# A change to a kernel

A Trainium2 kernel in raw Bass. Each change is traced through the code before it is run; then its result is given, and at the end why.

## The inputs

From the reference program:

~~~python
kernel_name = 'mk_gnn_resnorm_d2_gnn_r8_a703b8'
~~~

The reference program's inputs, by name, type and shape:

~~~text
x: float32 [6250, 160]
src: int32 [200000]
dst: int32 [200000]
edge_attr_16: float32 [200000, 16]
edge_attr_32: float32 [200000, 32]
edge_attr_4: float32 [200000, 4]
node_vec1: float32 [6250, 1]
L0_gnn_W1: float32 [64, 8, 64]
L0_gnn_W2: float32 [32, 8, 64]
L0_gnn_W3: float32 [64, 8, 32]
L0_gnn_W4: float32 [32, 8, 32]
L0_gnn_Wm: float32 [160, 160]
L0_gnn_bm: float32 [160]
L0_gnn_Wu: float32 [320, 160]
L0_gnn_bu: float32 [160]
L1_gnn_Wfc1: float32 [16, 64]
L1_gnn_Wfc2: float32 [64, 192]
L1_gnn_Wsc0: float32 [64, 64]
L1_gnn_Wsc1: float32 [32, 32]
L1_gnn_Wl1_0: float32 [64, 64]
L1_gnn_Wl1_1: float32 [32, 32]
L1_gnn_Wl2_s: float32 [96, 64]
L1_gnn_Wl2_v: float32 [96, 32]
L1_gnn_Wa: float32 [96, 1]
~~~

## The kernel

This version passes the check below. Parts that the changes do not touch are left out, as marked.

~~~python
import concourse.bass as bass
from concourse import mybir
from contextlib import ExitStack
import numpy as np
fp32 = mybir.dt.float32
bf16 = mybir.dt.bfloat16
i32 = mybir.dt.int32
ALU = mybir.AluOpType
ACT = mybir.ActivationFunctionType
AX = mybir.AxisListType
P = 128
N_NODES = 6250
# ... lines 13 to 15 left out
TILES = 1568
# ... lines 17 to 41 left out
QUAD = 4
QUADS = TILES // QUAD
# ... lines 44 to 54 left out
        self.step = SPAN // self.width
# ... lines 56 to 64 left out
    def sb(n, s, d=fp32):
        return ctx.enter_context(nc.sbuf_tensor(f"{stage}{g.name}_{n}", s, d))
    def sem(n):
        return nc.alloc_semaphore(name=f"{stage}{g.name}_{n}")
# ... lines 69 to 80 left out
    R.ones = sb("ones", [P, row])
# ... lines 82 to 92 left out
        R.ps_t, R.ps_eq, R.ps_g, R.ps_h, R.ps_s = banks
# ... lines 94 to 99 left out
    R.s_counted = sem("counted")
# ... lines 101 to 129 left out
        last = nc.vector.tensor_tensor(
            tile[:, par, :, :], R.digits[:, d, bass.ds(step * GROUPS, GROUPS)].unsqueeze(2).broadcast_to([P, GROUPS, size]),
            C["iota"][:, 0:size].unsqueeze(1).broadcast_to([P, GROUPS, size]), ALU.is_equal)
# ... lines 133 to 138 left out
        last = nc.tensor.matmul(R.ps_h[:, q, :, :], hi, lo, start=start and q == 0, stop=stop and q == Q - 1)
# ... lines 140 to 152 left out
        for par in range(2):
# ... lines 154 to 191 left out
        first = done[0]
        per_step = 2
        for par in range(2):
# ... lines 195 to 209 left out
        for par in range(2):
# ... lines 211 to 219 left out
        vb, ds = R.vb_row[:, 0:tiles], R.ds_row[:, :]
# ... lines 221 to 277 left out
        for par in range(2):
# ... lines 279 to 284 left out
        for par in range(2):
# ... lines 286 to 323 left out
        for par in range(2):
# ... lines 325 to 331 left out
    def step(s, first):
        act.wait_ge(R.s_hi_t_ps, s + 1)
        if not first:
            act.wait_ge(R.s_rank_ps, s)
        nc.scalar.copy(R.hi_t[:, :, :], R.ps_t[:, :, :]).then_inc(R.s_hi_t_ready, 1)
        nc.scalar.copy(R.hi_t32[:, :, :], R.ps_t[:, :, :]).then_inc(R.s_hi_t_ready, 1)
        for b in range(Q):
            act.wait_ge(R.s_eq_ps, s * Q + b + 1)
            nc.scalar.activation(R.earlier[:, 4 * b:4 * b + 4, :].rearrange("p (b q) n -> p b q n", q=Q), R.ps_eq[:, 2 * b:2 * b + 2, 0:Q, :], ACT.Relu).then_inc(R.s_earlier_ready, 1)
# ... lines 341 to 376 left out
        "iota": np.tile(np.arange(P, dtype=np.float32), (P, 1)),
# ... lines 378 to 399 left out
class Scatter:
    def __init__(self, ctx, nc, s_begun, name, width):
        self.name, self.width = name, width
        self.stage = ctx.enter_context(nc.sbuf_tensor(f"{name}_stage", [P, 2, CHUNK, width], fp32))
        self.place = ctx.enter_context(nc.sbuf_tensor(f"{name}_place", [P, 2, CHUNK], i32))
# ... lines 405 to 408 left out
def load_attributes(engine, S, parts, t, r, size=CHUNK):
    for dram, at in parts:
# ... lines 411 to 425 left out
        at = bass.ds(c * CHUNK, CHUNK)
# ... lines 427 to 442 left out
def load_rank_constants(nc, ctx, sem, A, ident, ident16, iota, first, stage=""):
    G0, G1 = A["groupings"]
    def sb(n, s, d=fp32):
        return ctx.enter_context(nc.sbuf_tensor(stage + n, s, d))
# ... lines 447 to 458 left out
    consts += [(ident, A["ident"]), (iota, A["iota"])] if first else [(not_earlier32, A["not_earlier"]), (tile_end, A["tile_end"])]
# ... lines 460 to 472 left out
    made = {"iota": iota16, "ident16": ident16[:, :], **{n: t[:, :] for n, t in sums.items()}, **{"visit_" + n: t for n, t in visit_no.items()}}
    return made if first else {**made, "own_group": own_group[:, :, :], "not_earlier": not_earlier[:, :], "tile_end": tile_end}
def gnn_kernel(nc, A, out, scratch):
    D0 = 160
    NS, NV = 64, 32
    VG = 4
# ... lines 479 to 488 left out
    with outer:
# ... lines 490 to 495 left out
        sb = sb_in(outer)
# ... lines 497 to 500 left out
        ident = sb("ident", [P, P])
        ident16 = sb("ident16", [P, P], bf16)
        iota = sb("iota", [P, P])
# ... lines 504 to 513 left out
        split_q = sb("split_q", [P, 2, QUADS])
        msgs = nc.dram_tensor("messages", (TRASH + PAD_TILES * P, MSG), fp32, kind="Internal").ap()
        W1_ = D0 + 1
        def edges_out_of_order(engine):
            return engine.value_load(out_of_order[0:1, 0:1], min_val=0, max_val=4 * SLOTS)
        with nc.cleanup_on_exit(), ExitStack() as ctx:
            sb, ps = sb_in(ctx), ps_in(ctx)
            def sem(n):
                return nc.alloc_semaphore(name=n)
# ... lines 523 to 532 left out
            with ExitStack() as pro:
                sb, ps = sb_in(pro), ps_in(pro)
                FULL, REST = TILES // P, TILES % P
# ... lines 536 to 546 left out
                first = sb("first", [P, BLOCKS])
# ... lines 548 to 552 left out
                before = sb("before", [P, P])
# ... lines 554 to 572 left out
                s_made, s_blank, s_dst, s_next, s_src_t, s_dst_t, s_first = (sem(n) for n in ("made", "blank", "dst", "next", "src_t", "dst_t", "first"))
# ... lines 574 to 784 left out
            with ExitStack() as main:
# ... lines 786 to 812 left out
                s_at, s_sel, s_xt_ps, s_y, s_ev = sem("at"), sem("sel"), sem("xt_ps"), sem("y"), sem("ev")
                s_mask, s_turn, s_attr = sem("mask"), sem("turn"), sem("attr")
                s_msg, s_mev, s_loc, s_place = sem("msg"), sem("mev"), sem("loc"), sem("place")
# ... lines 816 to 829 left out
                QB, QR = QUADS // P, QUADS % P
# ... lines 831 to 968 left out
                        def products(t, r):
                            n = t * 2 + r
                            for c, ready in ((S_, 8), (X_, YEV), (slice(NV + NS, D0), YEV)):
                                dve.wait_ge(s_ev, n * YEV + ready)
                                nc.vector.transpose(by_attr[:, r, :, c, :].rearrange("p k c h -> p c k h"), by_node[:, r, c, :]).then_inc(s_attr, 1)
# ... lines 974 to 1072 left out
                        def message(n, r, g):
                            act.wait_ge(s_msg, n * PAIRS0 + (PAIRS0 + g + 1))
                            nc.scalar.copy(stage[:, r, 2 * g:2 * g + 2, 0:D0], ps_m[g % BANKS][:, 0:2 * D0].rearrange("p (k c) -> p k c", k=2)).then_inc(s_mev, 1)
# ... lines 1076 to 1212 left out
            def sem(n):
                return nc.alloc_semaphore(name=n)
# ... lines 1215 to 1247 left out
                    def copy(w, r):
                        act.wait_ge(s_tp, w + 1)
                        nc.scalar.copy(acc_a[:, bass.ds(w * P, P)], ps_ta[r][:, 0:P]).then_inc(s_ta, 1)
# ... lines 1251 to 1264 left out
                    def add(t, u):
                        n = t * GROUP_UNROLL + u
                        k = dve.value_load(group_bucket[0:1, bass.ds(n, 1)], min_val=0, max_val=SRC_BUCKETS + 1)
                        dve.wait_ge(s_sum, n + (RINGZ + 1))
                        dve.wait_ge(s_add, n + BANKSZ)
                        at = bass.ds(k, 1)
                        nc.vector.tensor_tensor(acc[:, at, :], acc[:, at, :], ps_g[u % BANKSZ][:, 0:W1_].unsqueeze(1), ALU.add).then_inc(s_add, 1)
# ... lines 1272 to 1282 left out
                    def copy(w, r):
                        dve.wait_ge(s_tp, w + 1)
                        nc.vector.tensor_copy(acc_b[:, bass.ds(w * P, P)], ps_tb[r][0:NV + 1, 0:P]).then_inc(s_tb, 1)
# ... lines 1286 to 1314 left out
            def sem(n):
                return nc.alloc_semaphore(name="any_" + n)
# ... lines 1317 to 1357 left out
        with nc.cleanup_on_exit(), ExitStack() as ctx:
            sb, ps = sb_in(ctx, "z_"), ps_in(ctx, "z_")
            def sem(n):
                return nc.alloc_semaphore(name="z_" + n)
            RING = 2 * GPB0
            CX, CS, CY, CZ = 0, NV, NV + NS, P
# ... lines 1364 to 1385 left out
            ones = sb("ones", [P, 1])
            begun = sb("begun", [1, 8])
            ps_a = ps("ps_a", [P, 2, VG, 8 * 32])
# ... lines 1389 to 1485 left out
                        def products(t, h, g):
                            i, k = h * GPB0 + g, t * 2 + h
                            n = t * RING + i
                            if g == 0:
                                dve.wait_ge(s_o_ps, k + 1)
                            dve.wait_ge(s_rec[i // 2], (t + 1) * HALF)
                            nc.vector.tensor_tensor(rel[:, g % 2, :], rec[:, i, :, REC0 - 2].bitcast(i32), first_node[:, bass.ds(n * VG, VG)], ALU.subtract).then_inc(s_dve, 1)
                            dve.wait_ge(s_dve, n * 2 + first + 1)
                            oh = onehot[:, h, g * VG:(g + 1) * VG, :]
                            nc.vector.tensor_tensor(oh, iota[:, 0:8].unsqueeze(1).broadcast_to([P, VG, 8]),
                                                    rel[:, g % 2, :].unsqueeze(2).broadcast_to([P, VG, 8]), ALU.is_equal).then_inc(s_dve, 1)
                            dve.wait_ge(s_dve, n * 2 + first + 2)
                            dve.wait_ge(s_z, n + (RING - 1))
                            nc.vector.tensor_tensor(outer_p[:, g % 2, :, :, :], oh.unsqueeze(3).broadcast_to([P, VG, 8, 32]),
                                                    rec[:, i, :, 0:32].unsqueeze(2).broadcast_to([P, VG, 8, 32]), ALU.mult).then_inc(s_outer, 1)
# ... lines 1501 to 1640 left out
        with ExitStack() as ctx:
# ... lines 1642 to 1670 left out
            ps_f = [ps(f"ps_f{r}", [P, 512]) for r in range(2)]
# ... lines 1672 to 1680 left out
            s_f, s_fo, s_bo = sem("f"), sem("fo"), sem("bo")
            s_st = [sem(f"st{r}") for r in range(2)]
            s_w = sem("w")
            with nc.Block() as block:
# ... lines 1685 to 1791 left out
                def _(act):
# ... lines 1793 to 1798 left out
                    def products(t, r, first):
                        j = t * 2 + r
                        if not first:
                            act.wait_ge(s_st[r], t * 32)
                        act.wait_ge(s_f, j + 1)
                        nc.scalar.activation(f_out[:, r, :], ps_f[r][:, 0:D0], ACT.Copy, scale=vec[:, bass.ds(j, 1)]).then_inc(s_fo, 1)
# ... lines 1805 to 1824 left out
                def _(pe):
# ... lines 1826 to 1842 left out
                    def transposes(j, r, first):
# ... lines 1844 to 1847 left out
                        nc.tensor.transpose(ps_t[r][:, P:2 * P], x1[:, r, NV:D0], ident[:, :]).then_inc(s_t, 1)
                    def products(j, r, first):
                        if not first:
                            pe.wait_ge(s_fo, j - 1)
                            pe.wait_ge(s_bo, j - 1)
                        pe.wait_ge(s_x1t, j + 1)
                        for bank, c in ((ps_f[r], 0), (ps_s[r], D0)):
                            nc.tensor.matmul(bank[:, 0:D0], x1t[:, r, 0, :], wn_a[:, c:c + D0], start=True, stop=False)
                            last = nc.tensor.matmul(bank[:, 0:D0], x1t[:, r, 1, :], wn_b[:, c:c + D0], start=False, stop=True)
                        last.then_inc(s_f, 1)
# ... lines 1858 to 1877 left out
        with ExitStack() as ctx:
            sb, ps, sem = sb_in(ctx, "q_"), ps_in(ctx, "q_"), sem_in(ctx, "q_")
            AHEAD, BATCH = 4, 2 * QUAD
            RING = 2 * AHEAD
            PAIRS = BATCH // 2
            BATCHES = TILES // BATCH
            ROUNDS = BATCHES // AHEAD
# ... lines 1885 to 1891 stand in the diff
            in_last = sb("in_last", [P, 1])
            tile_slot = sb("tile_slot", [1, NODES_OUT], i32)
            counted = sb("counted", [P, 3], bf16)
            zero = sb("zero", [P, 1])
            a16 = sb("a16", [P, AHEAD, 2, QUAD * 16])
            a4 = sb("a4", [P, AHEAD, 2, QUAD * 4])
            index = sb("index", [P, AHEAD, BATCH], i32)
# ... lines 1899 to 1901 left out
            scal_t = sb("scal_t", [P, 2, P])
            hot_sum = sb("hot_sum", [P, AHEAD, 2, 32], bf16)
            hidden = sb("hidden", [P, 2, PAIRS, P])
            prod = sb("prod", [P, 2, BATCH, 2, D0])
            sums = sb("sums", [P, SLOTS_E + 1, W1_])
            full = sb("full", [P, 4, W1_])
            ta = sb("ta", [P, 4, 4, 32])
            tb = sb("tb", [P, 2, 4, 32])
            base = sb("base", [P, D0])
            made = sb("made", [P, OUT])
            gate = sb("gate", [P, 4])
            y = sb("y", [P, D0])
            stats = sb("stats", [P, 6])
            mean_var = sb("mean_var", [P, 2])
# ... lines 1916 to 1942 stand in the diff
            with nc.Block() as block:
                @block.sync
                def _(sp):
                    of16 = A["edge_attr_16"].rearrange("p t w -> (p t) w").rearrange("(j p v) w -> p j (v w)", p=P, v=QUAD)
                    of4 = A["edge_attr_4"].rearrange("p t w -> (p t) w").rearrange("(j p v) w -> p j (v w)", p=P, v=QUAD)
# ... lines 1948 to 1951 left out
                    def load_harmonics(t, h):
                        k = t * AHEAD + h
                        reached(sp, s_oh, k - AHEAD + 1)
                        sp.dma_start(a4[:, h, :, :], of4[:, bass.ds(k * 2, 2), :]).then_inc(s_a4[h], 16)
                    def load_base(i):
                        reached(sp, s_y, i)
# ... lines 1958 to 1961 left out
                    for h in range(AHEAD):
                        load_scalars(0, h)
# ... lines 1964 to 1970 stand in the diff
                    sp.dma_start(tile_slot[:, :], A["tile_slot"]).then_inc(s_w, 16)
                    S_, V_, A_ = A["Wl2_s"], A["Wl2_v"], A["Wa"]
                    al = D0
                    pieces = [(wl2[0:64, C0, 0:64], S_[0:64, :]), (wl2[0:64, C0, al:al + 1], A_[0:64, :]),
                              (wl2[64:96, C0, 64:96], V_[64:96, :]), (wl2[96:128, C0, 96:128], V_[64:96, :]),
                              (wl2[0:64, CX, 64:96], V_[0:64, :]), (wl2[64:96, CX, 0:64], S_[64:96, :]), (wl2[64:96, CX, al:al + 1], A_[64:96, :]),
                              (wl2[0:64, CY, 96:128], V_[0:64, :]), (wl2[96:128, CY, 0:64], S_[64:96, :]), (wl2[96:128, CY, al:al + 1], A_[64:96, :]),
# ... lines 1978 to 1981 left out
                    for tile, dram in pieces:
                        sp.dma_start(tile, dram).then_inc(s_w, 16)
# ... lines 1984 to 2004 left out
                def _(pool):
                    def gather(t, i):
# ... lines 2007 to 2010 left out
                        for v in range(QUAD):
                            reached(pool, s_fg[(v - UNDER_WAY) % INFLIGHT], (n + (v - UNDER_WAY) // INFLIGHT + 1) * LANDS)
                            pool.sem_inc(s_begun, 1)
                            nc.gpsimd.indirect_dma_start(out=fg[:, i, place_of(v), :], out_offset=None, in_=f_tab,
                                                         in_offset=bass.IndirectOffsetOnAxis(ap=index[:, i // 2, i % 2 * QUAD + v:i % 2 * QUAD + v + 1], axis=0)).then_inc(s_fg[v % INFLIGHT], 16)
# ... lines 2016 to 2021 left out
                def _(dve):
                    nc.vector.memset(wfc1[:, :, :], 0.0).then_inc(s_zero, 1)
                    nc.vector.memset(wl2[:, :, :], 0.0).then_inc(s_zero, 1)
                    nc.vector.memset(sums[:, :, :], 0.0).then_inc(s_prep, 1)
# ... lines 2026 to 2035 stand in the diff
                                                dst_q[:, bass.ds(k * 2, 2), :].rearrange("p j v -> p (j v)").unsqueeze(2).broadcast_to([P, BATCH, 32]),
                                                ALU.is_equal).then_inc(s_hot, 1)
                        dve.wait_ge(s_hot, k + 1)
# ... lines 2039 to 2061 stand in the diff
                            nc.vector.tensor_tensor(prod[:, h % 2, at, part, 0:NS], w[:, :, c:c + NS], fg[:, i, :, 0:NS], ALU.mult)
                        for part, c in enumerate((128, 160)):
                            last = nc.vector.tensor_tensor(prod[:, h % 2, at, part, NS:D0].rearrange("p v (i u) -> p v i u", u=NV),
# ... lines 2065 to 2080 stand in the diff
                        dve.sem_inc(s_begun, 1)
                        nc.vector.tensor_copy(sums[:, bass.ds(slot, 4), :].rearrange("p b w -> p (b w)"), zero[:, :].broadcast_to([P, 4 * W1_])).then_inc(s_clear, 1)
                        dve.wait_ge(s_clear, i + 1)
                    def finish(i):
                        dve.wait_ge(s_fr, i + 1)
                        nc.vector.tensor_scalar(gate[:, 0:1], made[:, D0 + 1:D0 + 2], 1.0, None, ALU.max).then_inc(s_gate, 1)
# ... lines 2087 to 2091 left out
                        nc.vector.tensor_scalar(gate[:, 3:4], made[:, D0:D0 + 1], gate[:, 2:3], gate[:, 2:3], ALU.mult, ALU.mult).then_inc(s_gate, 1)
                        dve.wait_ge(s_gate, i * 4 + 4)
                        dve.wait_ge(s_base, (i + 1) * 16)
                        nc.vector.scalar_tensor_tensor(y[:, :], made[:, 0:D0], gate[:, 3:4], base[:, :], ALU.mult, ALU.add).then_inc(s_y, 1)
                        dve.wait_ge(s_y, i + 1)
                        nc.vector.bn_stats(stats[:, :], y[:, :]).then_inc(s_bn, 1)
                        dve.wait_ge(s_w, WEIGHTS)
                        dve.wait_ge(s_bn, i + 1)
                        nc.vector.bn_aggr(mean_var[:, :], stats[:, :]).then_inc(s_var, 1)
                    def normalise(i):
                        dve.wait_ge(s_std, i + 1)
                        nc.vector.reciprocal(rstd[:, :], std[:, :]).then_inc(s_rstd, 1)
                        reached(dve, s_out, i * 16)
                        dve.wait_ge(s_rstd, i + 1)
                        nc.vector.tensor_scalar(x2[:, :], y[:, :], mean_var[:, 0:1], rstd[:, :], ALU.subtract, ALU.mult).then_inc(s_x2, 1)
                    def iteration(t, tile=None, before=None, last=False):
                        for h in range(AHEAD):
# ... lines 2109 to 2119 stand in the diff
                                clear(tile)
                            if h == 1 and before is not None:
# ... lines 2122 to 2131 stand in the diff
                    nc.vector.tensor_copy(counted[:, 1:2], in_last[:, :]).then_inc(s_cnt, 1)
                    dve.wait_ge(s_prep, 4)
                    iteration(0)
                    iteration(1)
                    iteration(2, 0)
# ... lines 2137 to 2143 stand in the diff
                        normalise(i)
# ... lines 2145 to 2156 stand in the diff
                            reached(act, landed, (k - AHEAD + 1) * (2 * LANDS))
                        act.sem_inc(s_begun, 1)
                        nc.scalar.copy(index[:, h, :], src_q[:, bass.ds(k * 2, 2), :].rearrange("p j v -> p (j v)")).then_inc(s_index, 1)
# ... lines 2160 to 2184 stand in the diff
                                if h in (1, 2):
# ... lines 2186 to 2193 stand in the diff
                                deviation(before)
                    for h in range(AHEAD):
                        indices(0, h)
                    act.wait_ge(s_w, WEIGHTS)
                    silu(0, 0)
# ... lines 2199 to 2201 left out
                    with act.Fori(3, ROUNDS - 1) as t:
                        iteration(t, t - DONE_LAG, t - DONE_LAG - 1)
                    iteration(ROUNDS - 1, ROUNDS - 3, ROUNDS - 4, last=True)
                    deviation(ROUNDS - 3)
# ... lines 2206 to 2212 stand in the diff
                def _(pe):
# ... lines 2214 to 2224 stand in the diff
                        for b in range(2):
                            for half in range(2):
# ... lines 2227 to 2307 stand in the diff
            AHEAD = 4
            RING = AHEAD * GPB1
            PAIRS = BATCH1 // 2
            wfc1 = sb("wfc1", [P, PAIRS, P])
# ... lines 2312 to 2321 left out
            scal_t = sb("scal_t", [P, P])
            hidden = sb("hidden", [P, 2, PAIRS, P])
            prod = sb("prod", [P, 2, BATCH1, 2, D0])
            run = sb("run", [P, 2, BATCH1, W1_])
            ones = sb("ones", [P, 1], bf16)
            ps_t = ps("ps_t", [P, 512])
            ps_h = ps("ps_h", [P, PAIRS, P])
            ps_w = ps("ps_w", [P, GPB1, 2, 2, 256])
            ps_m = ps("ps_m", [P, 2, 512])
            s_zero, s_w, s_prep, s_dve = (sem(n) for n in ("zero", "w", "prep", "dve"))
# ... lines 2332 to 2334 left out
            s_oh = sem("oh")
            s_scal, s_t, s_scal_t, s_h, s_hid = (sem(n) for n in ("scal", "t", "scal_t", "h", "hid"))
            s_wt = sem("wt")
            s_msg = sem("msg")
            s_m = sem("m")
# ... lines 2340 to 2345 left out
            def load_records(engine, visits, t, h, first):
                k = t * AHEAD + h
                if not first:
                    engine.wait_ge(s_msg, (k - AHEAD + 1) * GPB1)
                    engine.wait_ge(s_oh, k - AHEAD + 1)
                    engine.wait_ge(s_scal, k - AHEAD + 1)
                    engine.sem_inc(s_begun, 1)
                for v in visits:
                    row = engine.value_load(vis_start[0:1, bass.ds(k * BATCH1 + v, 1)], min_val=0, max_val=N_EDGES)
                    engine.dma_start(rec[:, h, v, :], rec1[bass.ds(row, P), :]).then_inc(s_rec[h], 16)
            with nc.Block() as block:
# ... lines 2357 to 2395 left out
                def _(dve):
                    with dve.If(edges_out_of_order(dve) > 0):
# ... lines 2398 to 2406 left out
                        def onehots(t, h, first=False):
# ... lines 2408 to 2411 left out
                            rows = rec[:, h, :, :]
# ... lines 2413 to 2420 left out
                        def message(t, h, g, step, first):
# ... lines 2422 to 2438 left out
                        def running(k, par, at, first=False):
# ... lines 2440 to 2444 left out
                            before = run[:, par, at - 1, :] if at else run[:, 1 - par, BATCH1 - 1, :]
# ... lines 2446 to 2478 left out
                def _(act):
                    with act.If(edges_out_of_order(act) > 0):
# ... lines 2481 to 2491 left out
                        def silu(k, par, first=False):
                            if not first:
                                act.wait_ge(s_wt, (k - 1) * GPB1)
                            act.wait_ge(s_h, k + 1)
                            nc.scalar.activation(hidden[:, par, :, :], ps_h[:, :, :], ACT.Silu, scale=0.25).then_inc(s_hid, 1)
# ... lines 2497 to 2532 left out
                def _(pe):
                    with pe.If(edges_out_of_order(pe) > 0):
# ... lines 2535 to 2542 left out
                        def hidden_layer(k, first=False):
                            if not first:
                                pe.wait_ge(s_hid, k)
                            pe.wait_ge(s_scal_t, k + 1)
                            for j in range(PAIRS):
                                last = nc.tensor.matmul(ps_h[:, j, :], wfc1[:, j, :], scal_t[:, :], start=(j == 0), stop=(j == PAIRS - 1))
                            last.then_inc(s_h, 1)
                        def edge_weights(k, par, g, first=False):
                            if g == 0:
                                pe.wait_ge(s_hid, k + 1)
                            if not first:
                                pe.wait_ge(s_msg, (k - 1) * GPB1 + g + 1)
                            for b in range(2):
                                for half in range(2):
                                    rows = slice(64 * half, 64 * half + 64)
                                    last = nc.tensor.matmul(ps_w[:, g, half, b, 0:192], hidden[rows, par, 2 * g + b, :], wfc2[rows, :],
                                                            start=True, stop=True, tile_position=(64 * half, 0))
                            last.then_inc(s_wt, 1)
# ... lines 2561 to 2615 left out
            wl2 = sb("wl2", [P, 6, OUT])
# ... lines 2617 to 2622 left out
            ta = sb("ta", [P, 2, 4, 4, 32])
            tb = sb("tb", [P, 2, 4, 4, 32])
# ... lines 2625 to 2638 left out
            s_last = sem("last")
# ... lines 2640 to 2736 left out
                        def features(i, r, first):
                            if not first:
                                act.wait_ge(s_o, i - 1)
                            act.wait_ge(s_t, i + 1)
                            for dst_t, src_t in ((ta, ps_ta), (tb, ps_tb)):
                                nc.scalar.copy(dst_t[:, r, :, :, :], src_t[r][:, :].rearrange("p (q c n) -> p c q n", q=4, c=4)).then_inc(s_ta, 1)
# ... lines 2743 to 2785 left out
                        def products(i, r, first):
                            if not first:
                                pe.wait_ge(s_y, i - 1)
                            pe.wait_ge(s_ta, i * 2 + 2)
                            for c in range(4):
                                nc.tensor.matmul(ps_o[r][:, 0:OUT], ta[:, r, c, :, :].rearrange("p q n -> p (q n)"), wl2[:, c, :], start=(c == 0), stop=False)
                            nc.tensor.matmul(ps_o[r][:, 0:OUT], tb[:, r, C0, :, :].rearrange("p q n -> p (q n)"), wl2[:, CB0, :], start=False, stop=False)
                            nc.tensor.matmul(ps_o[r][:, 0:OUT], tb[:, r, CZ, :, :].rearrange("p q n -> p (q n)"), wl2[:, CBZ, :], start=False, stop=True).then_inc(s_o, 1)
# ... lines 2794 to 2818 left out
    def pad(v, rows, value=0):
# ... lines 2820 to 2842 left out
    half = 2.0 ** -0.5
# ... lines 2844 to 2860 left out
    A, given = {"groupings": (G0, G1)}, {}
# ... lines 2862 to 2864 left out
        A[n] = nc.dram_tensor("in_" + n, v.shape, my.dt.from_np(v.dtype), kind="ExternalInput").ap()
# ... lines 2866 to 2870 left out
    S = {"rec0": scratch("rec0", (SLOTS, 34)), "rec1": scratch("rec1", (SLOTS, 22)), "f": scratch("f", (NODE_ROWS, 160)),
         "base": scratch("base", (NODE_ROWS, 160)), "sums": scratch("sums", (G1.visits, P, 161)), "tables0": tables(G0), "tables1": tables(G1)}
# ... lines 2873 to 2879 left out
~~~

## The check

Each version is built for the chip and then run in the instruction-level simulator with its race detector on. The run must end, and the outputs must be finite and agree with the reference within bounds. A version can fail by a data race, a semaphore race, a deadlock, NaN or inf, wrong values, a read of memory that it has not written, or a refusal by the build. The simulator fills memory that was never written with NaN and refuses most reads of bytes that still belong to an earlier tile.

## Change 1, to the kernel above

~~~diff
--- before.py
+++ after.py
@@ -1885,7 +1885,7 @@
             CX, CY, CZ, C0, CB0, CBZ = range(6)
             OUT = D0 + 2
             MORE = P - NV - 1
-            wfc1 = sb("wfc1", [P, 2, P])
+            wfc1 = sb("wfc1", [P, PAIRS, P])
             wfc2 = sb("wfc2", [P, 192])
             wl2 = sb("wl2", [P, 6, OUT])
             factor2 = sb("factor2", [P, 6])
@@ -1916,27 +1916,29 @@
             std = sb("std", [P, 1])
             rstd = sb("rstd", [P, 1])
             x2 = sb("x2", [P, D0])
-            ps_h = ps("ps_h", [P, 2, 512])
+            ps_h = ps("ps_h", [P, 512])
+            ps_f = ps("ps_f", [P, 512])
             ps_w = ps("ps_w", [P, 2, 2, 2, 256])
-            ps_m = ps("ps_m", [P, 512])
-            ps_a = ps("ps_a", [P, 512])
+            ps_m = ps("ps_m", [P, 2, 512])
+            LATE = 3
             s_zero, s_w, s_prep, s_scaled, s_cnt, s_clean = (sem(n) for n in ("zero", "w", "prep", "scaled", "cnt", "clean"))
-            s_harm, s_numbers = sem("harm"), sem("numbers")
             s_a16 = [sem(f"a16_{h}") for h in range(AHEAD)]
             s_a4 = [sem(f"a4_{h}") for h in range(AHEAD)]
             INFLIGHT, UNDER_WAY = 4, 3
             s_fg = [sem(f"fg{i}") for i in range(INFLIGHT)]
             LANDS = 16 * (QUAD // INFLIGHT)
             s_index, s_hot, s_hsum, s_oh = sem("index"), sem("hot"), sem("hsum"), sem("oh")
-            s_scal_t, s_h, s_hid, s_wt = (sem(n) for n in ("scal_t", "h", "hid", "wt"))
-            s_msg, s_m, s_add = sem("msg"), sem("m"), sem("add")
-            s_full, s_clear, s_ft, s_fc, s_fo, s_fr = (sem(n) for n in ("full", "clear", "ft", "fc", "fo", "fr"))
+            s_scal_t, s_hid, s_step = (sem(n) for n in ("scal_t", "hid", "step"))
+            s_msg, s_add = sem("msg"), sem("add")
+            s_full, s_clear, s_fc, s_fr = (sem(n) for n in ("full", "clear", "fc", "fr"))
             s_gate, s_y, s_bn, s_var, s_std, s_rstd, s_x2 = (sem(n) for n in ("gate", "y", "bn", "var", "std", "rstd", "x2"))
             s_base, s_out = sem("base"), sem("out")
             WEIGHTS = 16 * (10 + 15 + 3)
-            numbers, harmonics = ps_a[:, 0:32], ps_a[:, 32:32 + 4 * BATCH]
+            numbers = iota[:, 0:32]
             def place_of(v):
                 return v % 2 * 2 + v // 2
+            def stepped(engine, j):
+                engine.wait_ge(s_step, j + 2)
             def reached(engine, semaphore, value):
                 if not isinstance(value, int) or value > 0:
                     engine.wait_ge(semaphore, value)
@@ -1964,7 +1966,7 @@
                         load_harmonics(0, h)
                     sp.wait_ge(s_zero, 2)
                     for v in range(BATCH):
-                        sp.dma_start(wfc1[16 * v:16 * v + 16, v // 2 % 2, v % 2 * 64:v % 2 * 64 + 64], A["Wfc1"]).then_inc(s_w, 16)
+                        sp.dma_start(wfc1[16 * v:16 * v + 16, v // 2, v % 2 * 64:v % 2 * 64 + 64], A["Wfc1"]).then_inc(s_w, 16)
                     for v in range(2):
                         sp.dma_start(wfc2[64 * v:64 * v + 64, :], A["Wfc2"]).then_inc(s_w, 16)
                     sp.dma_start(in_last[:, :], A["in_last"]).then_inc(s_w, 16)
@@ -2026,10 +2028,9 @@
                     nc.vector.memset(counted[:, 0:1], 1.0).then_inc(s_prep, 1)
                     nc.vector.memset(counted[:, 2:3], 0.0).then_inc(s_prep, 1)
                     nc.vector.memset(zero[:, :], 0.0).then_inc(s_prep, 1)
-                    nc.vector.memset(ps_m[:, :], 0.0).then_inc(s_clean, 1)
+                    nc.vector.memset(ps_m[:, :, :], 0.0).then_inc(s_clean, 1)
                     def onehots(t, h):
                         k = t * AHEAD + h
-                        reached(dve, s_m, (k - AHEAD + 1) * 2)
                         dve.sem_inc(s_begun, 1)
                         oh = onehot[:, h, :, :]
                         nc.vector.tensor_tensor(oh, numbers.unsqueeze(1).broadcast_to([P, BATCH, 32]),
@@ -2039,23 +2040,17 @@
                         with nc.allow_low_precision("sums of four zeros and ones are exact"):
                             nc.vector.tensor_reduce(hot_sum[:, h, :, :], oh.rearrange("p (g v) m -> p g m v", v=QUAD), AX.X, ALU.add).then_inc(s_hsum, 1)
                         dve.wait_ge(s_a4[h], (t + 1) * 16)
-                        reached(dve, s_oh, k)
-                        nc.vector.tensor_copy(harmonics, a4[:, h, :, :].rearrange("p g w -> p (g w)")).then_inc(s_harm, 1)
-                        dve.wait_ge(s_harm, k + 1)
                         nc.vector.tensor_tensor(onehot_sh[:, h, :, :, :], oh.unsqueeze(2).broadcast_to([P, BATCH, 4, 32]),
-                                                harmonics.rearrange("p (v c) -> p v c", c=4).unsqueeze(3).broadcast_to([P, BATCH, 4, 32]),
+                                                a4[:, h, :, :].rearrange("p g (v c) -> p (g v) c", c=4).unsqueeze(3).broadcast_to([P, BATCH, 4, 32]),
                                                 ALU.mult).then_inc(s_oh, 1)
                     def scalars(t, h):
                         k = t * AHEAD + h
-                        reached(dve, s_h, k - 1)
                         dve.wait_ge(s_a16[h], (t + 1) * 16)
                         nc.vector.transpose(scal_t[:, h % 2, :], a16[:, h, :, :].rearrange("p g w -> p (g w)")).then_inc(s_scal_t, 1)
                     def message(t, h, g):
                         i, k = h * 2 + g, t * AHEAD + h
-                        reached(dve, s_m, (k - 2) * 2 + g + 1)
                         for landed in s_fg:
                             dve.wait_ge(landed, (k * 2 + g + 1) * LANDS)
-                        dve.wait_ge(s_wt, k * 2 + g + 1)
                         w = ps_w[:, g, :, :, :].rearrange("p v b w -> p (v b) w")
                         at = slice(g * QUAD, (g + 1) * QUAD)
                         for part, c in enumerate((0, 64)):
@@ -2065,16 +2060,15 @@
                                                            w[:, :, c:c + NV].unsqueeze(2).broadcast_to([P, QUAD, 3, NV]),
                                                            fg[:, i, :, NS:D0].rearrange("p v (i u) -> p v i u", u=NV), ALU.mult)
                         last.then_inc(s_msg, 1)
-                    def add(j):
+                    def add(j, g):
                         slots = [dve.value_load(slot_q[0:1, c, bass.ds(j, 1)], min_val=0, max_val=SLOTS_E) for c in range(2)]
-                        dve.wait_ge(s_m, j + 1)
                         dve.sem_inc(s_begun, 1)
                         for c in range(2):
                             reached(dve, s_add, j * 2 + c)
                             if c == 0:
                                 dve.sem_inc(s_begun, 1)
                             at = sums[:, bass.ds(slots[c], 1), :].rearrange("p o w -> p (o w)")
-                            nc.vector.scalar_tensor_tensor(at, ps_m[:, 0:W1_], split_q[:, c, bass.ds(j, 1)], at, ALU.mult, ALU.add).then_inc(s_add, 1)
+                            nc.vector.scalar_tensor_tensor(at, ps_m[:, g, 0:W1_], split_q[:, c, bass.ds(j, 1)], at, ALU.mult, ALU.add).then_inc(s_add, 1)
                     def clear(i):
                         slot = dve.value_load(tile_slot[0:1, bass.ds(i, 1)], min_val=0, max_val=SLOTS_E - 4)
                         dve.wait_ge(s_full, i + 1)
@@ -2109,11 +2103,12 @@
                             k = t * AHEAD + h
                             if not (last and h >= AHEAD - 2):
                                 scalars(t + (h + 2) // AHEAD, (h + 2) % AHEAD)
-                            message(t, h, 0)
-                            if not (isinstance(k, int) and k == 0):
-                                add(k * 2 - 1)
-                            message(t, h, 1)
-                            add(k * 2)
+                            for g in range(2):
+                                j = k * 2 + g
+                                stepped(dve, j)
+                                if not isinstance(j, int) or j >= LATE:
+                                    add(j - LATE, 1 - g)
+                                message(t, h, g)
                             if not (last and h == AHEAD - 1):
                                 onehots(t + (h + 1) // AHEAD, (h + 1) % AHEAD)
                             if h == 1 and tile is not None:
@@ -2122,10 +2117,8 @@
                                 normalise(before)
                             if h == 3 and tile is not None:
                                 finish(tile)
-                    nc.vector.tensor_copy(numbers, iota[:, 0:32]).then_inc(s_numbers, 1)
                     scalars(0, 0)
                     scalars(0, 1)
-                    dve.wait_ge(s_numbers, 1)
                     onehots(0, 0)
                     dve.wait_ge(s_w, WEIGHTS)
                     nc.vector.tensor_tensor(wl2[:, :, :], wl2[:, :, :], factor2[:, :].unsqueeze(2).broadcast_to([P, 6, OUT]), ALU.mult).then_inc(s_scaled, 1)
@@ -2137,7 +2130,9 @@
                     with dve.Fori(3, ROUNDS - 1) as t:
                         iteration(t, t - DONE_LAG, t - DONE_LAG - 1)
                     iteration(ROUNDS - 1, ROUNDS - 3, ROUNDS - 4, last=True)
-                    add(2 * BATCHES - 1)
+                    for j in range(2 * BATCHES, 2 * BATCHES + LATE):
+                        stepped(dve, j)
+                        add(j - LATE, 1 - j % 2)
                     normalise(ROUNDS - 3)
                     for i in (ROUNDS - 2, ROUNDS - 1):
                         finish(i)
@@ -2145,12 +2140,9 @@
                 @block.scalar
                 def _(act):
                     def silu(k, par):
-                        reached(act, s_wt, (k - 1) * 2)
-                        act.wait_ge(s_h, k + 1)
-                        for b in range(2):
-                            last = nc.scalar.activation(hidden[:, par, :, b * 64:b * 64 + 64].rearrange("p b (a e) -> p b a e", a=2),
-                                                        ps_h[:, b, 0:2 * P].rearrange("p (a b e) -> p b a e", a=2, b=PAIRS), ACT.Silu, scale=0.25)
-                        last.then_inc(s_hid, 1)
+                        act.wait_ge(s_step, 1 if isinstance(k, int) and k == 0 else k * 2)
+                        nc.scalar.activation(hidden[:, par, :, :].rearrange("p b (a e) -> p b a e", a=PAIRS),
+                                             ps_h[:, :].rearrange("p (a b e) -> p b a e", a=PAIRS, b=PAIRS), ACT.Silu, scale=0.25).then_inc(s_hid, 1)
                     def indices(t, h):
                         k = t * AHEAD + h
                         for landed in s_fg:
@@ -2160,25 +2152,25 @@
                     def take(i, added):
                         slot = act.value_load(tile_slot[0:1, bass.ds(i, 1)], min_val=0, max_val=SLOTS_E - 4)
                         act.wait_ge(s_add, added)
-                        reached(act, s_ft, i * 2)
                         act.sem_inc(s_begun, 1)
                         nc.scalar.copy(full[:, :, :], sums[:, bass.ds(slot, 4), :]).then_inc(s_full, 1)
                     def features(i, half):
-                        reached(act, s_fo, i)
-                        act.wait_ge(s_ft, i * 2 + half + 1)
-                        for b, (tile, c) in enumerate(((ta, 4), (tb, 2))):
+                        for tile, c, at in ((ta, 4, 0), (tb, 2, 256)):
                             nc.scalar.copy(tile[:, :, 2 * half:2 * half + 2, :],
-                                           ps_h[:, b, 256:256 + 64 * c].rearrange("p (q c n) -> p c q n", q=2, c=c)).then_inc(s_fc, 1)
+                                           ps_f[:, at:at + 64 * c].rearrange("p (q c n) -> p c q n", q=2, c=c)).then_inc(s_fc, 1)
                     def result(i):
                         reached(act, s_y, i)
-                        act.wait_ge(s_fo, i + 1)
-                        nc.scalar.copy(made[:, :], ps_h[:, 0, 256:256 + OUT]).then_inc(s_fr, 1)
+                        nc.scalar.copy(made[:, :], ps_f[:, 0:OUT]).then_inc(s_fr, 1)
                     def deviation(i):
                         act.wait_ge(s_var, i + 1)
                         nc.scalar.activation(std[:, :], mean_var[:, 1:2], ACT.Sqrt, bias=eps[:, :]).then_inc(s_std, 1)
                     def iteration(t, tile=None, before=None, last=False):
                         for h in range(AHEAD):
                             k = t * AHEAD + h
+                            if not last or h < AHEAD - 1:
+                                silu(k + 1, (h + 1) % 2)
+                            elif tile is not None:
+                                stepped(act, k * 2)
                             if tile is not None:
                                 if h == 0:
                                     take(tile, t * (4 * AHEAD) - 4)
@@ -2186,8 +2178,6 @@
                                     features(tile, h - 1)
                                 if h == 3:
                                     result(tile)
-                            if not last or h < AHEAD - 1:
-                                silu(k + 1, (h + 1) % 2)
                             if not last:
                                 indices(t + 1, h)
                             if h == 0 and before is not None:
@@ -2206,7 +2196,9 @@
                     for i in (ROUNDS - 2, ROUNDS - 1):
                         take(i, 4 * BATCHES)
                         for half in range(2):
+                            stepped(act, 2 * BATCHES + LATE + (i - ROUNDS + 2) * 3 + half)
                             features(i, half)
+                        stepped(act, 2 * BATCHES + LATE + (i - ROUNDS + 2) * 3 + 2)
                         result(i)
                         deviation(i)
                 @block.tensor
@@ -2214,11 +2206,9 @@
                     def hidden_layer(k, par):
                         reached(pe, s_hid, k)
                         pe.wait_ge(s_scal_t, k + 1)
-                        for a in (0, 2, 1, 3):
-                            rows = slice(a // 2 * 64, a // 2 * 64 + 64)
-                            last = nc.tensor.matmul(ps_h[:, a // 2, a % 2 * P:a % 2 * P + P], wfc1[rows, a % 2, :], scal_t[rows, par, :],
-                                                    start=True, stop=True, tile_position=(a // 2 * 64, 0))
-                        last.then_inc(s_h, 1)
+                        for a in range(PAIRS):
+                            last = nc.tensor.matmul(ps_h[:, a * P:a * P + P], wfc1[:, a, :], scal_t[:, par, :], start=True, stop=True)
+                        return last
                     def edge_weights(k, par, g):
                         pe.wait_ge(s_hid, k + 1)
                         reached(pe, s_msg, (k - 1) * 2 + g + 1)
@@ -2227,81 +2217,73 @@
                                 rows = slice(64 * half, 64 * half + 64)
                                 last = nc.tensor.matmul(ps_w[:, g, half, b, 0:192], hidden[rows, par, 2 * g + b, :], wfc2[rows, :],
                                                         start=True, stop=True, tile_position=(64 * half, 0))
-                        last.then_inc(s_wt, 1)
+                        return last
                     def node_sums(k, h, g, ones):
                         j = k * 2 + g
                         pe.wait_ge(s_oh, k + 1)
                         pe.wait_ge(s_msg, j + 1)
-                        reached(pe, s_add, j * 2)
+                        reached(pe, s_add, (j - 1) * 2)
                         for v in range(QUAD):
                             oh_sh = onehot_sh[:, h, g * QUAD + v, :, :].rearrange("p c m -> p (c m)")
                             for c in range(4):
                                 strip = slice(32 * c, 32 * c + 32)
-                                nc.tensor.matmul(ps_m[strip, 0:D0], oh_sh[:, strip], prod[:, h % 2, g * QUAD + place_of(v), 1 if c < 3 else 0, :],
+                                nc.tensor.matmul(ps_m[strip, g, 0:D0], oh_sh[:, strip], prod[:, h % 2, g * QUAD + place_of(v), 1 if c < 3 else 0, :],
                                                  start=(v == 0), stop=(c < 3 and v == QUAD - 1), tile_position=(0, 32 * c))
                         pe.wait_ge(s_hsum, k + 1)
-                        last = nc.tensor.matmul(ps_m[96:P, D0:W1_], hot_sum[:, h, g, :], counted[:, ones:ones + 1],
+                        return nc.tensor.matmul(ps_m[96:P, g, D0:W1_], hot_sum[:, h, g, :], counted[:, ones:ones + 1],
                                                 start=False, stop=True, tile_position=(0, 96))
-                        last.then_inc(s_m, 1)
-                    def features(i, half, k):
-                        reached(pe, s_hid, k)
+                    def features(i, half):
                         pe.wait_ge(s_full, i + 1)
                         if half:
                             pe.wait_ge(s_fc, i * 4 + 2)
                         else:
                             reached(pe, s_fr, i)
                         for q in range(2):
-                            nc.tensor.transpose(ps_h[:, 0, 256 + q * P:256 + (q + 1) * P], full[:, 2 * half + q, 0:P], ident[:, :])
-                            last = nc.tensor.matmul(ps_h[:, 1, 256 + q * 64:320 + q * 64], full[64:P, 2 * half + q, W1_ - P:W1_], ident[64:P, 64:P],
+                            nc.tensor.transpose(ps_f[:, q * P:(q + 1) * P], full[:, 2 * half + q, 0:P], ident[:, :])
+                            last = nc.tensor.matmul(ps_f[:, 256 + q * 64:320 + q * 64], full[64:P, 2 * half + q, W1_ - P:W1_], ident[64:P, 64:P],
                                                     start=True, stop=True, tile_position=(64, 0))
-                        last.then_inc(s_ft, 1)
-                    def products(i, k):
-                        reached(pe, s_hid, k)
+                        return last
+                    def products(i):
                         pe.wait_ge(s_fc, i * 4 + 4)
                         for c in range(4):
-                            nc.tensor.matmul(ps_h[:, 0, 256:256 + OUT], ta[:, c, :, :].rearrange("p q n -> p (q n)"), wl2[:, c, :], start=(c == 0), stop=False)
-                        nc.tensor.matmul(ps_h[:, 0, 256:256 + OUT], tb[:, 1, :, :].rearrange("p q n -> p (q n)"), wl2[:, CB0, :], start=False, stop=False)
-                        nc.tensor.matmul(ps_h[:, 0, 256:256 + OUT], tb[:, 0, :, :].rearrange("p q n -> p (q n)"), wl2[:, CBZ, :], start=False, stop=True).then_inc(s_fo, 1)
+                            nc.tensor.matmul(ps_f[:, 0:OUT], ta[:, c, :, :].rearrange("p q n -> p (q n)"), wl2[:, c, :], start=(c == 0), stop=False)
+                        nc.tensor.matmul(ps_f[:, 0:OUT], tb[:, 1, :, :].rearrange("p q n -> p (q n)"), wl2[:, CB0, :], start=False, stop=False)
+                        return nc.tensor.matmul(ps_f[:, 0:OUT], tb[:, 0, :, :].rearrange("p q n -> p (q n)"), wl2[:, CBZ, :], start=False, stop=True)
+                    def step(t, h, g, tile=None, hidden=True):
+                        k = t * AHEAD + h
+                        if not isinstance(k, int) or k * 2 + g >= LATE:
+                            node_sums(k - 2 + g, (h - 2 + g) % AHEAD, 1 - g, 0)
+                        last = edge_weights(k, h % 2, g)
+                        if g == 0 and hidden:
+                            last = hidden_layer(k + 1, (h + 1) % 2)
+                        if g == 0 and tile is not None:
+                            if h in (1, 2):
+                                last = features(tile, h - 1)
+                            if h == 3:
+                                last = products(tile)
+                        last.then_inc(s_step, 1)
                     def iteration(t, tile=None, last=False):
                         for h in range(AHEAD):
-                            k, before = t * AHEAD + h, (h - 1) % AHEAD
-                            first = isinstance(k, int) and k == 0
-                            edge_weights(k, h % 2, 0)
-                            if not first:
-                                node_sums(k - 1, before, 0, 0)
-                            if not last or h < AHEAD - 1:
-                                if tile is not None:
-                                    if h in (1, 2):
-                                        pe.wait_ge(s_fc, tile * 4 + 2 * h)
-                                    if h == 3:
-                                        pe.wait_ge(s_fr, tile + 1)
-                                hidden_layer(k + 1, (h + 1) % 2)
-                            edge_weights(k, h % 2, 1)
-                            if not first:
-                                node_sums(k - 1, before, 1, 0)
-                            if tile is not None:
-                                hidden = k + (1 if last and h == AHEAD - 1 else 2)
-                                if h < 2:
-                                    features(tile, h, hidden)
-                                if h == 2:
-                                    products(tile, hidden)
+                            step(t, h, 0, tile, not (last and h == AHEAD - 1))
+                            step(t, h, 1)
                     pe.wait_ge(s_w, WEIGHTS)
                     pe.wait_ge(s_scaled, 1)
                     pe.wait_ge(s_cnt, 1)
                     pe.wait_ge(s_clean, 1)
-                    hidden_layer(0, 0)
+                    hidden_layer(0, 0).then_inc(s_step, 1)
                     iteration(0)
                     iteration(1)
                     iteration(2, 0)
                     with pe.Fori(3, ROUNDS - 1) as t:
                         iteration(t, t - DONE_LAG)
                     iteration(ROUNDS - 1, ROUNDS - 3, last=True)
+                    node_sums(BATCHES - 2, AHEAD - 2, 1, 0).then_inc(s_step, 1)
                     for g in range(2):
-                        node_sums(BATCHES - 1, AHEAD - 1, g, 1 + g)
+                        node_sums(BATCHES - 1, AHEAD - 1, g, 1 + g).then_inc(s_step, 1)
                     for i in (ROUNDS - 2, ROUNDS - 1):
                         for half in range(2):
-                            features(i, half, BATCHES)
-                        products(i, BATCHES)
+                            features(i, half).then_inc(s_step, 1)
+                        products(i).then_inc(s_step, 1)
         sums_tab = scratch["sums"]
         with ExitStack() as ctx:
             sb, ps, sem = sb_in(ctx, "e_"), ps_in(ctx, "e_"), sem_in(ctx, "e_")
~~~

### Trace

1. Hunks in order.
 - `wfc1` grows from `[P, 2, P]` to `[P, PAIRS, P]`, where PAIRS = 4.
 - PSUM becomes `ps_h` 1 bank, `ps_f` 1, `ps_w` 4 KiB×2, `ps_m` 2. `LATE = 3`. Semaphores harm, numbers, h, wt, m, ft, fo are dropped and `s_step` is added. `numbers` becomes `iota[:, 0:32]`.
 - The wfc1 load is indexed by `v // 2`.
 - DVE: memset of both `ps_m` banks; `onehots` and `scalars` lose waits; `message` loses two waits; `add(j, g)`; `iteration` uses `stepped`; a tail loop of LATE adds.
 - ACT: `silu` waits on `s_step`; `take`, `features` and `result` lose waits; silu moves earlier.
 - PE: one `s_step` increment per step; `node_sums` runs three groups late; features and products use `ps_f`.

2. PSUM space. `ps_w` is 2·2·2·256·4 = 8192 bytes, 4 banks. `ps_h` 1, `ps_f` 1, `ps_m` 2 make 8. Before: `ps_h` 2, `ps_w` 4, `ps_m` 1, `ps_a` 1, also 8. It fits. SBUF grows by 1 KiB per partition for `wfc1`, a small growth.

3. The numbering of `s_step`. The first `hidden_layer(0, 0).then_inc(s_step, 1)` makes 1. Step j = 2k+g then makes j + 2. `stepped(engine, j)` waits for j + 2, so it waits for step j complete. TensorE matmuls complete in program order per the Trainium skill's TensorEngine page, so the last matmul's increment covers every earlier one. Only PE increments it. Tail: 2·BATCHES steps give 2B + 1; three node_sums give 2B+2 to 2B+4, matching `stepped(dve, j)` for j = 2B..2B+2. Then each tile i gives two features and one products: j = 2B+3, +4, +5, then +6, +7, +8. ACT waits 2B + LATE + idx·3 + half, and +2. These agree.

4. Node sums in step j: `node_sums(k - 2 + g, (h - 2 + g) % AHEAD, 1 - g, 0)`. For g=0, group (k−2)·2+1 = j−3. For g=1, group (k−1)·2+0 = 2k−2 = j−3. Good. At k=1, g=1: j=3, group 0, h index 0. Right. Integer guard `k * 2 + g >= LATE` skips j=0..2. Last step j = 2B−1 does group 2B−4; tail does 2B−3 (BATCHES−2, g 1), 2B−2, 2B−1. `add(j - LATE, 1 - g)` has bank (j−3)%2 = 1−g. Tail add: `1 - j % 2`, j=2B gives 1 = (2B−3)%2. Good.

5. `counted` column: the final group uses ones `1 + g`: column 1 for 2B−2, and 2 for 2B−1, as before.

6. Does DVE's `message(t,h,g)` read `ps_w` after PE wrote it? `stepped(dve, j)` covers edge_weights of step j. PE's `edge_weights(k, …)` waits `s_msg >= (k-1)*2+g+1`, the message that last read bank pair g. The increment sits on the last product of the message, and VectorE is strict FIFO. The four writers of `prod` lead with two unsignalled ones, unchanged in form, and both parts' reads of `ps_w` precede it on the queue.

7. Does message overwrite `prod[:, h % 2, at g]` while node_sums still reads it? Message j writes the buffer of group j−4. Old wait: `s_m >= (k-2)*2+g+1`, group j−4 done. Now `stepped(dve, j)`: step j includes node_sums(j−3), so group j−4 is done in step j−1. Ordered.

8. Do `onehots` for k+1 overwrite `onehot[:, h+1]`, `hot_sum`, `onehot_sh` used by batch k−3? It is issued after message(k, 1), which waited for step 2k+1 with node_sums(2k−2), batch k−1. Batch k−3's groups are done. In the prologue the first trips write fresh slots. Closed by step 7's wait.

9. `onehots` without `harmonics`: reads `a4[:, h]` after `s_a4[h]` wait; sp reload waits `s_oh >= k-AHEAD+1`, whose increment sits on the multiply reading a4. `a4` of `[P, 2, 16]` viewed `p g (v c) -> p (g v) c`, c=4: (g v) merges steps 16 and 4 with 4 v's, uniform. BATCH = 8, giving `[P, 8, 4]`. `numbers` is now SBUF `iota`, loaded earlier by another stage. The output dtype is not shown but unchanged.

10. `scalars(k+2)` overwrites `scal_t[:, h%2]` last read by hidden_layer(k). It dropped `reached(dve, s_h, k-1)` for its own k, that is hidden layer (own k)−2. It is issued at the head of iteration k; before it, DVE passed `stepped(dve, 2k-1)`, value 2k+1. hidden_layer(k) runs in step 2(k−1) = 2k−2, done. For k=0, scalars(2) writes slot 0, read by hidden_layer(0), whose increment makes `s_step` 1. In iteration(0) h=0, `scalars(0, 2)` comes before `stepped(dve, 0)`. What orders it? Before it DVE runs `scalars(0,0)`, `scalars(0,1)`, `onehots(0,0)`, the `s_w` wait, the wl2 scaling, `counted` copy and `dve.wait_ge(s_prep, 4)`. PE first waits `s_w`, `s_scaled`, `s_cnt`, `s_clean`, and only then hidden_layer(0) reads `scal_t[:, 0]`. So PE begins after DVE's scaling and count copy.

11. Is there another wait inside `scalars`? It has `dve.wait_ge(s_a16[h], (t + 1) * 16)` for h=2: a DMA into `a16`, loaded in the prologue, with no tie to PE. Old code: for own k=2, `reached(dve, s_h, 1)` held it until hidden_layer(0) finished. The new one holds nothing. Could unprinted lines hold a wait? The lines around the prologue between the wl2 scaling and `iteration(0)` are shown: context lines at the hunk `@@ -2122` end with the scaling, then 2131 to 2136 print `counted[:, 1:2]`, `s_prep` wait, `iteration(0)`. The hunk covers 10 lines before to 8 after; the after lines are scalars, scalars, onehots, `s_w` wait, and scaling, joined to the printed `counted` copy. No `s_step` wait appears. In `iteration`, the lines before `scalars(...)` are `for h` and `k = ...`. So scalars(0,2)'s transpose writes `scal_t[:, 0, :]` with no wait on any PE progress.

12. Timing check. PE's four matmuls of hidden_layer(0) start once `s_cnt` fires, which is the count copy's completion. DVE, after `s_prep >= 4`, already met, issues the transpose at once when `a16[2]` has landed. The two are concurrent and nothing orders them: a write of `scal_t` bank 0 against matmul reads of the same bytes. A detector that works by ordering reports it on every schedule.

13. Does the transpose's own k pass by another route: `s_zero`, `s_hot` waits in `onehots(0,0)`? Those are DVE's own. No ordering from PE. The suspicion stands.

14. Remaining places. `silu(k)` waits `s_step >= 2k`, that is step 2k−2 with hidden_layer(k) and edge_weights(k−1, 0) only; it writes `hidden[:, k%2]` last read by edge_weights(k−2, 1), step 2k−3, done. `ps_h` reuse: PE waits `s_hid >= k`. `ps_m` bank g reuse: `reached(pe, s_add, (j - 1) * 2)` covers group j−2. Does this deadlock? Step j's node_sums(j−3) needs add(j−5), which DVE issues after stepped(j−2). Its `s_msg >= j-2` needs message j−3, already past. edge_weights needs message j−2, issued after step j−2. All progress.

15. `take`'s `full` overwrite: features of the previous tile are read before its products, covered by `result`'s step. `features(tile, h-1)` on ACT at h=1 follows `silu(k+1)`, which waits step 2k, the step holding PE's features. `result` at h=3 follows `silu(k+1)` or `stepped(act, k*2)`. PE reaches `s_add` for take via `4*AHEAD*t − 4`: adds up to group 8t−3. At h=0 DVE has issued these by step 8t, and PE needs `s_full` only at step 8t+2. This closes.

16. Weighing: the one open place is the first iteration's transpose into `scal_t[:, 0]`, certain to be unordered on every schedule; counts, banks and shapes elsewhere agree. The forecast is a data race between DVE's transpose for batch 2 and PE's hidden layer for batch 0.

Verdict before the run: it fails with a data race (chance of passing: 12 in 100).

### Result

The version failed with a data race.

~~~text
RaceCondition: Single-core race (core 0)
READ(q_scal_t) without proper synchronization with prior op WRITE(q_scal_t) which is DVE instruction #3690, but this READ is only synchronized with DVE instructions through #3689.
Prior Instruction I-12490 : DVE StreamTranspose wait:S[q_a16_2]>=16 out=[dt.float32@q_scal_t_set:[[256, 128], [1, 128]]] in=[dt.float32@q_a16_set+256:[[512, 128], [1, 128]]]  update:S[q_scal_t]++1
Current Instruction I-15271 :  PE Matmult wait:S[q_scal_t]>=1 out=[dt.float32@q_ps_h_set:[[512, 128], [1, 128]]] in=[dt.float32@q_scal_t_set:[[256, 128], [1, 128]], dt.float32@q_wfc1_set:[[512, 128], [1, 128]]] start_tensor_calc=True stop_tensor_calc=True tile_size=(128, 128) tile_position=(0, 0) 
~~~

## Trying a fix

Steps 10 to 12 found it: the message's DVE #3690, I-12490, reads `q_a16_set+256`, so it is `scalars(0, 2)`, and the PE Matmult I-15271 is in `hidden_layer(0, 0)`. Since `hidden_layer(0, 0)` makes `s_step` 1, DVE can wait for 1 after its `s_cnt` increment and before `iteration(0)`.

~~~diff
--- before.py
+++ after.py
@@ -2124,4 +2124,5 @@
                     nc.vector.tensor_tensor(wl2[:, :, :], wl2[:, :, :], factor2[:, :].unsqueeze(2).broadcast_to([P, 6, OUT]), ALU.mult).then_inc(s_scaled, 1)
                     nc.vector.tensor_copy(counted[:, 1:2], in_last[:, :]).then_inc(s_cnt, 1)
+                    dve.wait_ge(s_step, 1)
                     dve.wait_ge(s_prep, 4)
                     iteration(0)
~~~

All that PE needs before its first increment, namely `s_w`, `s_scaled`, `s_cnt`, `s_clean` and `s_scal_t` at 1, is issued before the new wait, so it cannot deadlock. Every later `scalars` follows a `stepped` that covers the last reader: own batch 3 has no earlier reader than `hidden_layer(1, 1)` in step 0. No count or space changes. The remaining risk is a second fault hidden by this early one, perhaps in a left-out line; recounting the `ps_f`, `ps_m`, `prod` and `full` reuse finds none. Chance of passing: 88 in 100.

The patched version passed the check.

The patched version passed the check; it was not run on a chip. The patch cures the fault: the wait gives up only the overlap of batch 2's transpose with `hidden_layer(0, 0)`, which had to go, and keeps the whole change. A guard for k = 2 inside `scalars` is another place. Of what the forecast lists, `s_w` is raised by `sp`'s DMAs, and DVE passes `dve.wait_ge(s_w, WEIGHTS)` before the new wait.

## Why change 1 failed

A slot that another engine reads may be written again only after a wait that covers its last reader. The old `reached(dve, s_h, k - 1)` in `scalars` gave that. A chip could compute wrong values (not run): the Trainium skill's architecture page calls unsynchronised access to the same memory a real hazard. Layer 0 could read batch 2's values. The rule applied is the message's.

The trace in hindsight. The forecast was right, and steps 10 and 11 decided it; the patched version bears them out. Step 6, "two unsignalled ones": three of the four `prod` writes carry no increment. Step 11, "2131 to 2136": the `counted` copy follows the hunk that ends at 2131, so the range is 2132 to 2136. Its list of the hunk's after lines gives five of the eight; the first three close `iteration`. Step 13, "`s_zero`, `s_hot` waits in `onehots(0,0)`": `onehots` does not wait on `s_zero`, and its `s_a4[h]` wait is a DMA's. Step 14, "only": step 2k−2 also holds node sums once past `LATE`, and at some steps features or products. Step 12's "bank 0" is slot 0 of an SBUF tensor, not a PSUM bank. Step 9's loading of `iota` rests on left-out lines. Step 15, "PE reaches `s_add` for take": the wait is ACT's, `act.wait_ge(s_add, added)` in `take`; the count of groups is right.

To carry over. When a per-stage semaphore is folded into one step counter, check each removed buffer-reuse wait at its first reuse too, since the prologue and first iteration may issue the write before any wait on the new counter.
